# A change to a kernel

A Trainium2 kernel in raw Bass. Each change is traced through the code before it is run; then its result is given, and at the end why.

## The inputs

From the reference program:

~~~python
kernel_name = 'mk_conv_seq_d1_conv_nhwc192_r2_188ace'
~~~

The reference program's inputs, by name, type and shape:

~~~text
x: float32 [8, 64, 64, 96]
L0_conv_u_w: float32 [288, 96]
L0_conv_u_b: float32 [288]
L0_conv_v_w: float32 [288, 96]
L0_conv_v_b: float32 [288]
L0_conv_o_w: float32 [96, 288]
L0_conv_o_b: float32 [96]
L0_conv_rpe1_pos_w: float32 [256, 1]
L0_conv_rpe1_pos_b: float32 [256]
L0_conv_rpe1_lw: float32 [3, 256, 256]
L0_conv_rpe1_lb: float32 [3, 256]
L0_conv_rpe1_out_w: float32 [288, 256]
L0_conv_rpe1_out_b: float32 [288]
L0_conv_rpe2_pos_w: float32 [256, 1]
L0_conv_rpe2_pos_b: float32 [256]
L0_conv_rpe2_lw: float32 [3, 256, 256]
L0_conv_rpe2_lb: float32 [3, 256]
L0_conv_rpe2_out_w: float32 [288, 256]
L0_conv_rpe2_out_b: float32 [288]
~~~

## The kernel

This version passes the check below. Parts that the changes do not touch are left out, as marked.

~~~python
import itertools
import concourse.bass as bass
from concourse import mybir
from contextlib import ExitStack
IMAGES, HEIGHT, WIDTH, E = 8, 64, 64, 96
D = 288
RPE, LAYERS = 256, 3
EPS = 1e-8
P = 128
H = P // 2
NB = 4
STEPS = HEIGHT // 2
HALVES = IMAGES // NB
ALL_STEPS = HALVES * STEPS
KE = E + 1
NCH = D // E
UNIT = 8
UNITS = D // UNIT
RC = RPE // P
TOK = NB * P
CH = 4
CHUNKS = STEPS // CH
PAIRS = 4
STAGES = 3
EARLY = 256
ROOT_GUESS = 0x1FBD1DF5
def tno_kernel(nc, x, x_eT, u_wT, u_b, v_wT, v_b, o_wT, o_b, pos_w, pos_b, lwT, lb, out_wT, out_b, out):
    f32, f32r, i32 = mybir.dt.float32, mybir.dt.float32r, mybir.dt.int32
    ALU, ACT, AX = mybir.AluOpType, mybir.ActivationFunctionType, mybir.AxisListType
    ctx = ExitStack()
    with ctx:
        base = -(-nc.sbuf_base // 32) * 32
        def place(name, shape, offset, dtype=f32):
            return nc.alloc_sbuf_tensor_at(name, shape, dtype, offset=base + offset)
        V_BYTES = STEPS * D * NB * 4
        v = place("v", [P, STEPS * NB, D], 0)
        w_raw = place("w_raw", [KE, 2, D], 0)
        x_all = place("x_all", [P, STEPS, NB, E], V_BYTES - STEPS * NB * E * 4)
        R0 = 79104
        r_lw = place("r_lw", [P, 2, LAYERS, RC, RPE], R0)
        r_ow = place("r_ow", [P, 2, RC, D], R0 + 12288)
        r_ob = place("r_ob", [1, 2, D], R0 + 16896)
        V = V_BYTES
        U_BYTES = D * NB * 4
        u_in = place("u_in", [P, CH, NB, D], V)
        x_e = place("x_e", [E, 2, TOK], V + 18432)
        x_e1 = place("x_e1", [E, CH, TOK], V + 18432)
        XHL = [22528, 28160]
        xh = [place(f"xh{k}", [KE, TOK], V + XHL[k], f32r) for k in range(2)]
        xl = [place(f"xl{k}", [KE, TOK], V + XHL[k] + 2048, f32r) for k in range(2)]
        xa = [place(f"xa{k}", [P, NB, E], V + (26624, 49152)[k]) for k in range(2)]
        u_out = place("u_out", [P, NB, D], V + 32256)
        g = place("g", [KE, 2, NCH, TOK], V + 36864, f32r)
        g1 = [place(f"g1{k}", [KE, 2, NCH, TOK], V + 26624 + 12288 * k, f32r) for k in range(2)]
        x_n = place("x_n", [P, CH * NB, E], V + 18432)
        stage = [place(f"stage{k}", [P, 2, H, UNIT], V + U_BYTES * (2, 3, 1)[k]) for k in range(STAGES)]
        toepA = [place(f"toepA{k}", [P, UNIT, P], V + (50688, 40960)[k]) for k in range(2)]
        toepB = [place(f"toepB{k}", [P, UNIT, P], V + (28160, 32256)[k]) for k in range(2)]
        vt = [place(f"vt{k}", [P, UNIT, P], V + (36864, 45056)[k]) for k in range(2)]
        r_h = place("r_h", [P, 2, RC, P], V + 36864)
        r_sq = place("r_sq", [P, 2, RC, P], V + 38912)
        r_in = place("r_in", [P, 2, RC, P], V + 40960)
        x_sq = place("x_sq", [P, CH * NB, E], V + 43008)
        r_a = place("r_a", [P, 2, D], V + 50688)
        r_diag = place("r_diag", [P, 2, P], V + 52992)
        r_pos = place("r_pos", [P, P], V + 54016)
        r_ones = place("r_ones", [P, P], V + 54528)
        r_posi = place("r_posi", [P, P], V + 55040, i32)
        wo_raw = place("wo_raw", [KE, NCH, E], V + 55552)
        r_pw = place("r_pw", [P, 2, 2, RC], V + 32256)
        r_lb = place("r_lb", [P, 2, LAYERS, RC], V + 32288)
        K = V + 56704
        wv = place("wv", [KE, 2, D], K, f32r)
        wu = place("wu", [KE, 2, D], K + 2304, f32r)
        wo = place("wo", [KE, 2, NCH, E], K + 4608, f32r)
        ident = place("ident", [P, P], K + 6912)
        rn = place("rn", [P, ALL_STEPS * NB], K + 7424)
        n_tmp = place("n_tmp", [P, 3, CH * NB + 2], K + 8448)
        assert base + K + 8672 <= nc.sbuf_usable_end
        ps = ctx.enter_context(nc.psum_tensor("ps", [P, 8, 512], f32))
        X_BANK, O_BANK, Y_BANK = 6, 7, 4
        VT_BANK = 4
        SET_BANK = [0, 2]
        u_dram = nc.dram_tensor("u_dram", (HALVES, STEPS, P, D * NB), f32, kind="Internal").ap()
        a_dram = nc.dram_tensor("a_dram", (2, UNITS, P, UNIT), f32, kind="Internal").ap()
        def sem(name):
            return ctx.enter_context(nc.semaphore(name))
        x_all_loaded = sem("x_all_loaded")
        weights_loaded, wo_loaded, wo_split = sem("weights_loaded"), sem("wo_loaded"), sem("wo_split")
        w_split = sem("w_split")
        pos_loaded, rpe_loaded = sem("pos_loaded"), sem("rpe_loaded")
        zeroed, consts_ready, positions = sem("zeroed"), sem("consts_ready"), sem("positions")
# ... lines 93 to 96 left out
        xn_loaded, squared, norms_summed, norms_ready = (
            sem("xn_loaded"), sem("squared"), sem("norms_summed"), sem("norms_ready"))
# ... lines 99 to 101 left out
        projected, silu_done = sem("projected"), sem("silu_done")
        rows_set, g_rows_set = sem("rows_set"), sem("g_rows_set")
        ua_stored = [sem(f"ua_stored{k}") for k in range(2)]
        ub_stored = sem("ub_stored")
        u_loaded = [sem(f"u_loaded{k}") for k in range(CH)]
        ug_part, ug_ready, y_transposed = sem("ug_part"), sem("ug_ready"), sem("y_transposed")
        gh_ready, gl_ready = sem("gh_ready"), sem("gl_ready")
        o_projected, o_ready = sem("o_projected"), sem("o_ready")
        xe_loaded = [[sem(f"xe_loaded{h}{k}") for k in range((2, CH)[h])] for h in range(2)]
        o_stored = [[sem(f"o_stored{h}{k}") for k in range((2, CH)[h])] for h in range(2)]
        stage_loaded = [sem(f"stage_loaded{k}") for k in range(STAGES)]
        toepA_ready, toepB_ready = sem("toepA_ready"), sem("toepB_ready")
        vt_transposed, vt_ready = sem("vt_transposed"), sem("vt_ready")
        toep_zeroed = sem("toep_zeroed")
        columns_done, conv_done, conv_out = sem("columns_done"), sem("conv_done"), sem("conv_out")
        def wait(engine, semaphore, count):
            if isinstance(count, int) and count <= 0:
                return
            engine.wait_ge(semaphore, count)
        def chunks(engine, body, alone=1, after=None, tail=2):
            for c in range(alone):
                body(c, c == 0, False)
            if after:
                after()
            with engine.Fori(alone, CHUNKS - tail) as c:
                body(c, False, False)
            for c in range(CHUNKS - tail, CHUNKS):
                body(c, False, c == CHUNKS - 1)
        def conv_through(engine, half, unit):
            engine.wait_ge(conv_out, UNITS * half + unit + 1)
        block = ctx.enter_context(nc.Block())
        @block.sync
        def _(sp):
            def rows_of(half, step, steps, i):
                j, first = step // (STEPS // 2), STEPS * half + 2 * (step % (STEPS // 2))
                return x[first:first + 2 * steps].rearrange("s (q c) (j i e) -> j i c (s q) e", q=2, j=2, i=2)[j, i]
            def tokens_of(array, half, step):
                j, first = step // (STEPS // 2), STEPS * half + 2 * (step % (STEPS // 2))
                return array[first:first + 2].rearrange("s e (j m) -> j e s m", j=2)[j]
            def load_x_all(c):
                wait(sp, x_all_loaded, 32 * c)
                for i in range(2):
                    sp.dma_start(x_all[H * i:H * i + H, CH * c:CH * (c + 1)].rearrange("p s n e -> p (s n) e"),
                                 rows_of(0, CH * c, CH, i)).then_inc(x_all_loaded, 16)
            load_x_all(0)
            sp.dma_start(r_pw[:, 0], pos_w).then_inc(pos_loaded, 16)
            sp.dma_start(r_pw[:, 1], pos_b).then_inc(pos_loaded, 16)
            sp.dma_start(w_raw[0:E, 0], v_wT).then_inc(weights_loaded, 16)
            sp.dma_start(w_raw[E:KE, 0], v_b).then_inc(weights_loaded, 16)
            sp.dma_start(w_raw[0:E, 1], u_wT).then_inc(weights_loaded, 16)
            sp.dma_start(w_raw[E:KE, 1], u_b).then_inc(weights_loaded, 16)
            load_x_all(1)
            sp.dma_start(r_lb[:], lb).then_inc(rpe_loaded, 16)
            for n in range(2):
                sp.dma_start(r_lw[:, n], lwT[n].rearrange("l (c p) o -> p l c o", p=P)).then_inc(rpe_loaded, 16)
# ... lines 157 to 161 left out
            def store_a():
                sp.wait_ge(a_ready, 2)
                for n in range(2):
                    sp.dma_start(a_dram[n].rearrange("u k c -> k u c"),
                                 r_a[:, n].rearrange("p (u c) -> p u c", c=UNIT)).then_inc(a_stored, 16)
            def load_norms(j):
                sp.wait_ge(norms_summed, CHUNKS + j)
                for i in range(2):
                    sp.dma_start(x_n[H * i:H * i + H], rows_of(1, CH * j, CH, i)).then_inc(xn_loaded, 16)
            def load_xa(t, r):
                for i in range(2):
                    sp.dma_start(xa[r % 2][H * i:H * i + H], rows_of(1, t, 1, i)).then_inc(xa_loaded[r % 2], 16)
            def load_u(half, t, r):
                sp.dma_start(u_in[:, r % CH].rearrange("p n c -> p (n c)"),
                             u_dram[half, bass.ds(t, 1)].rearrange("s p m -> p (s m)")).then_inc(u_loaded[r % CH], 16)
            def store_u(half, t, source, stored):
                sp.wait_ge(silu_done, PAIRS * (STEPS * half + t) + PAIRS)
                sp.dma_start(u_dram[half, bass.ds(t, 1)].rearrange("s p m -> p (s m)"),
                             source.rearrange("p n c -> p (n c)")).then_inc(stored, 16)
            def load_xe(half, t, r):
                k = r % (2, CH)[half]
                sp.dma_start((x_e, x_e1)[half][:, k].rearrange("e (s m) -> e s m", s=2), tokens_of(x_eT, half, t)
                             ).then_inc(xe_loaded[half][k], 16)
            def store_out(half, t, r):
                k = r % (2, CH)[half]
                sp.wait_ge(o_ready, STEPS * half + t + 1)
                sp.dma_start(tokens_of(out, half, t), (x_e, x_e1)[half][:, k].rearrange("e (s m) -> e s m", s=2)
                             ).then_inc(o_stored[half][k], 16)
            def load_stage(half, n):
                k = n % STAGES
                if n >= STAGES:
                    sp.wait_ge(toepA_ready, 2 * (UNITS * half + n - STAGES + 1))
                    sp.wait_ge(toepB_ready, 2 * (UNITS * half + n - STAGES + 1))
                src = a_dram[0, n]
                runs = bass.AP(src.tensor, src.offset, [[UNIT, H], [UNITS * P * UNIT, 2], [1, H * UNIT]])
                for i in range(2):
                    sp.dma_start(stage[k][H * i:H * i + H].rearrange("p a k c -> p a (k c)"), runs
                                 ).then_inc(stage_loaded[k], 16)
            def after_networks():
                store_a()
                sp.wait_ge(a_stored, 32)
                load_stage(0, 0)
                load_stage(0, 1)
            def phase_a(c, first, last):
                if c + 3 < CHUNKS:
                    load_x_all(c + 3)
                for r in range(CH):
                    store_u(0, CH * c + r, u_in[:, r % 2], ua_stored[r % 2])
            for c in range(CHUNKS):
                if c == LAYERS + 1:
                    after_networks()
                phase_a(c, c == 0, c == CHUNKS - 1)
            def phase_c(half):
                if half == 0:
                    sp.wait_ge(ua_stored[1], 16 * (STEPS // 2))
                    load_norms(0)
                load_stage(half, 2)
                for n in range(STAGES, UNITS):
                    load_stage(half, n)
                    if half == 0 and n % 4 == 2 and n // 4 < CHUNKS:
                        load_norms(n // 4)
                    if n == 24:
                        if half == 0:
                            sp.wait_ge(ua_stored[0], 16 * (STEPS // 2))
                            load_xa(0, 0)
                            load_xa(1, 1)
                        else:
                            sp.wait_ge(ub_stored, 16 * STEPS)
                        load_u(half, 0, 0)
                if half:
                    for k in range(2):
                        sp.wait_ge(o_stored[0][k], 16 * (STEPS // 2))
                else:
                    sp.wait_ge(norms_summed, 2 * CHUNKS)
                for k in range((2, CH)[half]):
                    load_xe(half, k, k)
                for k in (2, 3, 1):
                    n = UNITS - STAGES + (2, 3, 1).index(k)
                    sp.wait_ge(toepA_ready, 2 * (UNITS * half + n + 1))
                    sp.wait_ge(toepB_ready, 2 * (UNITS * half + n + 1))
                    load_u(half, k, k)
            def phase_b0():
                sp.wait_ge(x_transposed, STEPS + 1)
                load_xa(2, 2)
                def body(c, first, last):
                    for r in range(CH):
                        t = CH * c + r
                        if not (first and r == 0) and not (last and r > 0):
                            sp.wait_ge(y_transposed, NCH * t)
                            load_u(0, t + 3, r + 3)
                        if t + 3 < STEPS:
                            sp.wait_ge(x_transposed, STEPS + t + 2)
                            load_xa(t + 3, r + 1)
                        if not first or r >= 2:
                            sp.wait_ge(o_stored[0][r % 2], 32 * c + 16 * (r // 2))
                            load_xe(0, t, r)
                        if not (first and r == 0):
                            store_out(0, t - 1, r + 1)
                        if t == STEPS - 1:
                            for n in range(2):
                                sp.wait_ge(y_transposed, NCH * (t + n))
                                load_stage(1, n)
                        store_u(1, t, u_out, ub_stored)
                for c in range(CHUNKS):
                    body(c, c == 0, c == CHUNKS - 1)
                store_out(0, STEPS - 1, STEPS - 1)
            def phase_b1():
                def body(c, first, last):
                    for r in range(CH):
                        t = CH * c + r
                        if not (first and r == 0) and not (last and r > 0):
                            sp.wait_ge(y_transposed, NCH * STEPS + NCH * t)
                            load_u(1, t + 3, r + 3)
                        if not (first and r < CH - 1) and not (last and r == CH - 1):
                            up = (r + 1) // CH
                            sp.wait_ge(o_stored[1][(r + 1) % CH], 16 * c + 16 * up)
                            load_xe(1, t + 1, r + 1)
                        if not first or r >= 2:
                            store_out(1, t - 2, r + 2)
# ... lines 281 to 288 left out
            for k in range(2):
                sp.wait_ge(o_stored[0][k], 16 * (STEPS // 2))
            for k in range(CH):
                sp.wait_ge(o_stored[1][k], 16 * (STEPS // CH))
        @block.gpsimd
        def _(pool):
            nc.gpsimd.memset(ident[:], 0.0).then_inc(zeroed, 1)
            nc.gpsimd.memset(r_ones[:], 1.0).then_inc(zeroed, 1)
            pool.wait_ge(zeroed, 2)
            nc.gpsimd.affine_select(out=ident[:], in_=ident[:], compare_op=ALU.not_equal, fill=1.0, base=0,
                                    pattern=[[-1, P]], channel_multiplier=1).then_inc(consts_ready, 1)
            nc.gpsimd.iota(r_posi[:], pattern=[[-1, P]], base=WIDTH - 1, channel_multiplier=0).then_inc(positions, 1)
            pool.wait_ge(positions, 1)
            nc.gpsimd.tensor_copy(r_pos[:], r_posi[:]).then_inc(positions, 1)
            def scale(xs, source, r):
                factor = rn[:, bass.ds(xs * NB, NB)].unsqueeze(2).to_broadcast([P, NB, E])
                nc.gpsimd.tensor_tensor(out=xa[r % 2][:], in0=source, in1=factor, op=ALU.mult).then_inc(x_scaled, 1)
            def scale_a0(t, c, r):
                pool.wait_ge(norms_ready, c + 1)
                wait(pool, x_transposed, t - 1)
                scale(t, x_all[:, bass.ds(t, 1)].rearrange("p s n e -> p (s n) e"), r)
            def scale_a1(t, loads, chunk, r):
                pool.wait_ge(norms_ready, CHUNKS + chunk + 1)
                pool.wait_ge(xa_loaded[r % 2], 32 * loads)
                scale(STEPS + t, xa[r % 2][:], r)
            def square(source, target):
                nc.gpsimd.tensor_tensor(out=target, in0=source, in1=source, op=ALU.mult).then_inc(squared, 1)
            def square_a0(c, r):
                if r == 0:
                    pool.wait_ge(x_all_loaded, 32 * (c + 1))
                    wait(pool, norms_summed, c)
                square(x_all[:, bass.ds(CH * c + r, 1)].rearrange("p s n e -> p (s n) e"),
                       x_sq[:, NB * r:NB * (r + 1)])
            def square_a1(j):
                pool.wait_ge(xn_loaded, 32 * (j + 1))
                square(x_n[:], x_n[:])
            for r in range(2):
# ... lines 326 to 328 left out
            def phase_a(c, first, last):
                for r in range(CH):
                    scale_a0(CH * c + r, c, r)
                    if first and r == 0:
                        square_a0(1, CH - 2)
                        square_a0(1, CH - 1)
                    if not (isinstance(c, int) and c >= CHUNKS - 2):
                        for k in ((), (0,), (1,), (2, 3))[r]:
                            square_a0(c + 2, k)
            chunks(pool, phase_a)
            def zero(tile, count):
                for k in range(2):
                    nc.gpsimd.memset(tile[H * k:H * k + H, :, H - H * k:P - H * k], 0.0).then_inc(toep_zeroed, 1)
                    pool.wait_ge(toep_zeroed, count + k + 1)
            pool.wait_ge(a_stored, 32)
            zero(toepA[0], 0)
            pool.wait_ge(norms_summed, CHUNKS)
            pool.wait_ge(x_scaled, STEPS)
            zero(toepA[1], 2)
            zero(toepB[1], 4)
            pool.wait_ge(projected, PAIRS * STEPS)
            zero(toepB[0], 6)
            for j in range(CHUNKS):
                square_a1(j)
            for t in range(2):
                scale_a1(t, 1, 0, t)
            def gate(half, t, r, loads, start=0, end=D):
                pool.wait_ge(u_loaded[r % CH], 16 * CHUNKS * half + 16 * loads)
                tile = u_in[:, r % CH, :, start:end]
                return nc.gpsimd.tensor_tensor(
                    out=tile, in0=tile, in1=v[:, bass.ds(t * NB, NB), start:end], op=ALU.mult)
            def open_b(half):
                conv_through(pool, half, EARLY // UNIT - 1)
                gate(half, 0, 0, 1, 0, EARLY).then_inc(ug_part, 1)
                conv_through(pool, half, UNITS - 1)
                pool.wait_ge(ug_part, half + 1)
                gate(half, 0, 0, 1, EARLY, D).then_inc(ug_ready, 1)
            open_b(0)
            def body0(c, first, last):
                for r in range(CH):
                    t = CH * c + r
                    if not (last and r == CH - 1):
                        gate(0, t + 1, r + 1, c + 1 + (r + 1) // CH).then_inc(ug_ready, 1)
                    if not (last and r >= CH - 2):
                        scale_a1(t + 2, 2 * c + (r // 2 + 2), c + (r + 2) // CH, r)
            chunks(pool, body0)
            pool.wait_ge(projected, 2 * PAIRS * STEPS)
            zero(toepB[0], 8)
            pool.wait_ge(o_projected, STEPS)
            zero(toepA[1], 10)
            pool.wait_ge(ub_stored, 16 * STEPS)
            zero(toepB[1], 12)
            open_b(1)
            def body1(c, first, last):
                for r in range(CH):
                    if not (last and r == CH - 1):
                        gate(1, CH * c + (r + 1), r + 1, c + 1 + (r + 1) // CH).then_inc(ug_ready, 1)
            chunks(pool, body1)
        @block.scalar
        def _(act):
            def high_x(xs, r, bank=X_BANK):
                act.wait_ge(x_transposed, xs + 1)
                wait(act, projected, PAIRS * (xs - 1))
                nc.scalar.copy(xh[r % 2][0:E], ps[0:E, bank]).then_inc(xh_ready, 1)
            def silu(xs, pair, target):
                act.wait_ge(projected, PAIRS * xs + (pair + 1))
                b = 2 * (pair % 2)
                nc.scalar.activation(target, ps[:, b:b + 2, 0:D], ACT.Silu).then_inc(silu_done, 1)
            def silu_v(half, t, pair):
                if half:
                    act.wait_ge(ug_ready, t + 1)
                silu(STEPS * half + t, pair, v[:, bass.ds(t * NB + 2 * pair, 2)])
            def silu_u(half, t, pair, tile, stored, count):
                wait(act, stored, count)
                silu(STEPS * half + t, 2 + pair, tile[:, 2 * pair:2 * pair + 2])
            def high_g(m, k, bank, tile, free):
                act.wait_ge(y_transposed, NCH * m + (k + 1))
                wait(act, o_projected, free)
                nc.scalar.copy(tile[0:E, 0, k], ps[0:E, bank]).then_inc(gh_ready, 1)
            high_x(0, 0)
            def phase_a(c, first, last):
                for r in range(CH):
                    t = CH * c + r
                    if not (last and r == CH - 1):
                        high_x(t + 1, r + 1)
                    for pair in range(2):
                        silu_v(0, t, pair)
                    for pair in range(2):
                        silu_u(0, t, pair, u_in[:, r % 2], ua_stored[r % 2], 32 * c + 16 * (r // 2))
            chunks(act, phase_a)
            def phase_c(half):
                def evacuate_vt(n):
                    N = UNITS * half + n
                    act.wait_ge(vt_transposed, N + 1)
                    wait(act, conv_done, N - 1)
                    nc.scalar.copy(vt[n % 2][:], ps[:, VT_BANK:VT_BANK + 2].rearrange("p b (c m) -> p (b c) m", m=P)
                                   ).then_inc(vt_ready, 1)
                def evacuate_y(n):
                    act.wait_ge(conv_done, UNITS * half + n + 1)
                    bank = SET_BANK[n % 2]
                    nc.scalar.copy(v[:, :, UNIT * n:UNIT * n + UNIT],
                                   ps[:, bank:bank + 2].rearrange("p b (c m) -> p m (b c)", m=P)).then_inc(conv_out, 1)
                evacuate_vt(0)
                for n in range(UNITS):
                    if n + 1 < UNITS:
                        evacuate_vt(n + 1)
                    elif half == 0:
                        high_x(STEPS, 0)
                    evacuate_y(n)
            def body0(c, first, last):
                for r in range(CH):
                    t = CH * c + r
                    start = first and r == 0
                    if not start and not (last and r == CH - 1):
                        high_x(STEPS + t + 1, r + 1)
                    banks = [Y_BANK + (NCH * r + k) % 2 for k in range(NCH)]
                    if start:
                        for pair in range(2):
                            silu_v(1, t, pair)
                    for k in range(2):
                        high_g(t, k, banks[k], g, t)
                    if not start:
                        for pair in range(2):
                            silu_v(1, t, pair)
                    high_g(t, 2, banks[2], g, t)
                    for pair in range(2):
                        silu_u(1, t, pair, u_out, ub_stored, 16 * t)
                    if start:
                        high_x(STEPS + 1, 1)
            def body1(c, first, last):
                for r in range(CH):
                    t = CH * c + r
                    for k in range(NCH):
                        high_g(STEPS + t, k, NCH * (r % 2) + k, g1[r % 2], 0 if first and r < 2 else STEPS + t - 1)
# ... lines 463 to 467 left out
        def _(dve):
            links = [0]
            def link(instruction):
                links[0] += 1
                instruction.then_inc(dve_chain, 1)
                dve.wait_ge(dve_chain, links[0])
            def inverse(total, root, inv):
                ts, stt = nc.vector.tensor_scalar, nc.vector.scalar_tensor_tensor
                steps = [lambda: ts(root.bitcast(i32), total.bitcast(i32), 1, None, ALU.logical_shift_right),
                         lambda: ts(root.bitcast(i32), root.bitcast(i32), float(ROOT_GUESS), None, ALU.add)]
                for _ in range(3):
                    steps += [lambda: nc.vector.reciprocal(inv, root),
                              lambda: stt(out=inv, in0=inv, scalar=0.5, in1=total, op0=ALU.mult, op1=ALU.mult),
                              lambda: stt(out=root, in0=root, scalar=0.5, in1=inv, op0=ALU.mult, op1=ALU.add)]
                return steps + [lambda: ts(root, root, EPS, None, ALU.add)]
            def set_x_rows(k):
                nc.vector.memset(xh[k][E:KE].bitcast(f32), 1.0).then_inc(rows_set, 1)
                nc.vector.memset(xl[k][E:KE].bitcast(f32), 0.0).then_inc(rows_set, 1)
            for k in range(2):
                set_x_rows(k)
            dve.wait_ge(x_all_loaded, 32)
            for r in (2, 3):
                nc.vector.tensor_tensor(out=x_sq[:, NB * r:NB * (r + 1)], in0=x_all[:, r], in1=x_all[:, r],
                                        op=ALU.mult).then_inc(squared, 1)
            dve.wait_ge(pos_loaded, 2 * 16)
            dve.wait_ge(positions, 2)
            for n in range(2):
                for c in range(RC):
# ... lines 496 to 498 left out
            def norms(first_step, steps, batch, layer=None):
# ... lines 500 to 506 left out
                def piece(k):
                    if k == 0:
                        dve.wait_ge(norms_summed, batch + 1)
                        if layer is not None:
                            dve.wait_ge(rpe_summed, layer + 1)
                            nc.vector.tensor_scalar(total[:, cols:wide], ps[:, 7, 0:2 * P:P], 1.0 / RPE, None, ALU.mult)
                    else:
                        dve.wait_ge(norm_chain, links * batch + k)
                    small[k]().then_inc(norm_chain if k < links else norms_ready, 1)
                    if k == links and layer is not None:
                        link(nc.vector.reciprocal(inv[:, cols:wide], root[:, cols:wide]))
# ... lines 518 to 521 left out
            def sum_squares(steps, x2, batch, squares):
                dve.wait_ge(squared, squares)
                nc.vector.reduce_sum(n_tmp[:, 0, 0:steps * NB], x2, axis=AX.X).then_inc(norms_summed, 1)
            def sum_a0(c):
                sum_squares(CH, x_sq[:], c, CH * (c + 1))
            def sum_a1(j):
                sum_squares(CH, x_n[:], CHUNKS + j, CH * CHUNKS + j + 1)
            def norms_a0(c, layer=None):
                return norms(CH * c, CH, c, layer)
            def norms_a1(j):
                return norms(STEPS + CH * j, CH, CHUNKS + j)
            def run(pieces):
                for piece in pieces:
                    piece()
            def rpe_square():
                nc.vector.tensor_tensor(out=r_sq[:], in0=r_h[:], in1=r_h[:], op=ALU.mult).then_inc(rpe_squared, 1)
            def rpe_norm(layer):
                dve.wait_ge(rpe_spread, layer + 1)
                for c in range(RC):
                    nc.vector.scalar_tensor_tensor(out=r_in[:, :, c], in0=r_h[:, :, c], scalar=0.0,
                                                   in1=ps[:, 4, 0:2 * P].rearrange("p (n k) -> p n k", n=2),
                                                   op0=ALU.max, op1=ALU.mult).then_inc(rpe_normed, 1)
            def rpe_finish(layer):
                if layer == 0:
                    dve.wait_ge(rpe_loaded, 7 * 16)
                dve.wait_ge(rpe_layer, layer + 1)
                for n in range(2):
                    if layer == LAYERS:
# ... lines 550 to 558 left out
            def low_x(xs, r, bank=X_BANK):
                dve.wait_ge(xh_ready, xs + 1)
                nc.vector.tensor_tensor(out=xl[r % 2][0:E], in0=ps[0:E, bank], in1=xh[r % 2][0:E].bitcast(f32),
                                        op=ALU.subtract).then_inc(xl_ready, 1)
            sum_a0(0)
            run(norms_a0(0))
            rpe_square()
            dve.wait_ge(weights_loaded, 4 * 16)
            for n, w in enumerate((wv, wu)):
                nc.vector.tensor_copy(w[:, 0], w_raw[:, n]).then_inc(w_split, 1)
                dve.wait_ge(w_split, 2 * n + 1)
                nc.vector.tensor_tensor(out=w[:, 1], in0=w_raw[:, n], in1=w[:, 0].bitcast(f32), op=ALU.subtract
                                        ).then_inc(w_split, 1)
            low_x(0, 0)
            def phase_a(c, first, last):
                networks = isinstance(c, int) and c <= LAYERS
                for r in range(CH):
                    if not (last and r == CH - 1):
                        low_x(CH * c + (r + 1), r + 1)
                    if r == 0 and not last:
                        pieces = norms_a0(c + 1, c if networks else None)
                    if r < 2 and not last:
                        half_way = len(pieces) // 2
                        run(pieces[half_way * r:half_way * (r + 1)])
                    if networks and r == 2:
                        rpe_norm(c)
                    if networks and r == 3:
                        rpe_finish(c)
                    if r == 3 and not (isinstance(c, int) and c >= CHUNKS - 2):
                        sum_a0(c + 2)
            sum_a0(1)
            chunks(dve, phase_a, LAYERS + 1)
            dve.wait_ge(wo_loaded, 2 * 16)
            for n, (w, raw) in enumerate(((wo[0:E], wo_raw[0:E]), (wo[E:KE, :, 0:1], wo_raw[E:KE, 0:1]))):
                nc.vector.tensor_copy(w[:, 0], raw).then_inc(wo_split, 1)
                dve.wait_ge(wo_split, 2 * n + 1)
                nc.vector.tensor_tensor(out=w[:, 1], in0=raw, in1=w[:, 0].bitcast(f32), op=ALU.subtract).then_inc(wo_split, 1)
            def phase_c(half):
                def toeplitz(axis, n):
                    N = UNITS * half + n
                    dve.wait_ge(stage_loaded[n % STAGES], 32 * ((UNITS // STAGES) * half + n // STAGES + 1))
                    for k in range(2):
                        rows = slice(H * k, H * k + H)
                        nc.vector.tensor_copy(
                            (toepA, toepB)[axis][n % 2][rows, :, rows],
                            stage[n % STAGES][rows, axis].rearrange("p k c -> p c k")[:, :, ::-1]
                        ).then_inc((toepA_ready, toepB_ready)[axis], 1)
                toeplitz(0, 0)
                if half:
                    add_x(0, STEPS - 1, STEPS - 1, 16 * (STEPS // 2))
                dve.wait_ge(projected, PAIRS * STEPS * (half + 1))
                toeplitz(1, 0)
                if half:
                    dve.wait_ge(o_projected, STEPS)
                toeplitz(0, 1)
                if half:
                    dve.wait_ge(ub_stored, 16 * STEPS)
                toeplitz(1, 1)
                for n in range(UNITS):
                    if n + 2 < UNITS:
                        dve.wait_ge(columns_done, UNITS * half + n + 1)
                        toeplitz(0, n + 2)
                    if half == 0 and n % 4 == 0 and n // 4 < CHUNKS:
                        sum_a1(n // 4)
                        pieces = iter(norms_a1(n // 4))
                    if half == 0:
                        run(itertools.islice(pieces, 4))
                    if n + 2 < UNITS:
                        dve.wait_ge(conv_done, UNITS * half + n + 1)
                        toeplitz(1, n + 2)
                if half == 0:
                    set_x_rows(0)
                    low_x(STEPS, 0)
            def set_rows(half, tiles):
                dve.wait_ge(conv_done, UNITS * (half + 1))
                for tile in tiles:
                    for k, value in enumerate((1.0, 0.0)):
                        nc.vector.memset(tile[E:KE, k, 0].bitcast(f32), value).then_inc(g_rows_set, 1)
            def low_g(m, k, bank, tile):
                dve.wait_ge(gh_ready, NCH * m + (k + 1))
                nc.vector.tensor_tensor(out=tile[0:E, 1, k], in0=ps[0:E, bank], in1=tile[0:E, 0, k].bitcast(f32),
                                        op=ALU.subtract).then_inc(gl_ready, 1)
            def add_x(half, t, r, loads):
                k = r % (2, CH)[half]
                tile = (x_e, x_e1)[half][:, k]
                dve.wait_ge(xe_loaded[half][k], loads)
                dve.wait_ge(o_projected, STEPS * half + t + 1)
                bank = O_BANK if half == 0 else 6 + r % 2
                nc.vector.tensor_tensor(out=tile, in0=ps[0:E, bank], in1=tile, op=ALU.add).then_inc(o_ready, 1)
            def body0(c, first, last):
                for r in range(CH):
                    t = CH * c + r
                    start = first and r == 0
                    if not start and not (last and r == CH - 1):
                        low_x(STEPS + t + 1, r + 1)
                    banks = [Y_BANK + (NCH * r + k) % 2 for k in range(NCH)]
                    low_g(t, 0, banks[0], g)
                    low_g(t, 1, banks[1], g)
                    if not start:
                        add_x(0, t - 1, r + 1, 32 * c + 16 * ((r - 1) // 2) + 16)
                    low_g(t, 2, banks[2], g)
                    if start:
                        low_x(STEPS + 1, 1)
            def body1(c, first, last):
                for r in range(CH):
                    t = CH * c + r
                    if not first or r >= 2:
                        add_x(1, t - 2, r + 2, 16 * c + (16 if r >= 2 else 0))
                    for k in range(NCH):
                        low_g(STEPS + t, k, NCH * (r % 2) + k, g1[r % 2])
# ... lines 669 to 678 left out
        def _(pe):
            def rpe_part(layer, r):
# ... lines 681 to 696 left out
                elif r == 3:
                    pe.wait_ge(rpe_normed, RC * (layer + 1))
                    for n in range(2):
                        if layer < LAYERS:
# ... lines 701 to 711 left out
            SPLIT = ((0, 0), (1, 0), (0, 1))
            def transpose_x(xs, r, bank=X_BANK):
                pe.wait_ge(x_scaled, xs + 1)
                wait(pe, xl_ready, xs)
                for n in range(NB):
                    last = nc.tensor.transpose(ps[0:E, bank, n * P:(n + 1) * P], xa[r % 2][:, n], ident[:])
                last.then_inc(x_transposed, 1)
            def project(xs, r, pair):
                pe.wait_ge(xl_ready, xs + 1)
                wait(pe, silu_done, PAIRS * xs + (pair - 1))
                w = (wv, wu)[pair // 2]
                for n in range(2 * (pair % 2), 2 * (pair % 2) + 2):
# ... lines 724 to 727 left out
            def transpose_g(half, t, r, k, bank, free):
                m = STEPS * half + t
                pe.wait_ge(ug_ready, m + 1)
                wait(pe, gl_ready, free)
                columns = ps[0:E, bank].rearrange("p (s i q c) -> p s q i c", s=2, i=2, q=2)
                for n in range(NB):
                    last = nc.tensor.transpose(columns[:, n // 2, n % 2], u_in[:, r % CH, n, k * E:(k + 1) * E], ident[:])
                last.then_inc(y_transposed, 1)
            def project_out(m, tile, bank, free, which=range(NCH)):
                for k in which:
                    if k == 0:
                        wait(pe, o_ready, free)
                    pe.wait_ge(gl_ready, NCH * m + (k + 1))
                    rows = KE if k == 0 else E
                    for s, (gp, wp) in enumerate(SPLIT):
# ... lines 743 to 750 left out
            def phase_a(c, first, last):
                for r in range(CH):
                    t = CH * c + r
                    if not (last and r == CH - 1):
                        transpose_x(t + 1, r + 1)
                    if isinstance(c, int) and c <= LAYERS:
                        rpe_part(c, r)
                    for pair in range(PAIRS):
                        project(t, r, pair)
            chunks(pe, phase_a, LAYERS + 1)
            def phase_c(half):
                def transpose_v(n):
                    N = UNITS * half + n
                    wait(pe, vt_ready, N)
                    for c in range(UNIT):
                        last = nc.tensor.transpose(ps[:, VT_BANK + c // NB, (c % NB) * P:(c % NB + 1) * P],
                                                   v[:, :, UNIT * n + c], ident[:])
                    last.then_inc(vt_transposed, 1)
                def zeroed_for(n):
                    return ((2, 8), (4, 6)) if half == 0 else ((2, 10), (12, 14))
                def along_columns(n):
                    N = UNITS * half + n
                    if n < 2:
                        pe.wait_ge(toep_zeroed, zeroed_for(n)[n][0])
                    pe.wait_ge(toepA_ready, 2 * (N + 1))
                    if n >= 2:
                        conv_through(pe, half, n - 2)
                    for c in range(UNIT):
                        last = nc.tensor.matmul(ps[:, SET_BANK[n % 2] + c // NB, (c % NB) * P:(c % NB + 1) * P],
                                                toepA[n % 2][:, c], v[:, :, UNIT * n + c],
                                                start=(c % NB == 0), stop=False, skip_group_check=True)
                    last.then_inc(columns_done, 1)
                def along_rows(n):
                    N = UNITS * half + n
                    if n < 2:
                        pe.wait_ge(toep_zeroed, zeroed_for(n)[n][1])
                    pe.wait_ge(vt_ready, N + 1)
                    pe.wait_ge(toepB_ready, 2 * (N + 1))
                    for c in range(UNIT):
                        last = nc.tensor.matmul(ps[:, SET_BANK[n % 2] + c // NB, (c % NB) * P:(c % NB + 1) * P],
                                                vt[n % 2][:, c], toepB[n % 2][:, c],
                                                start=False, stop=True, skip_group_check=True)
                    last.then_inc(conv_done, 1)
                pe.wait_ge(silu_done, PAIRS * STEPS * (half + 1) - 2)
                transpose_v(0)
                for n in range(UNITS):
                    if n < 2:
                        pe.wait_ge(silu_done, PAIRS * STEPS * (half + 1) - 1 + n)
                    along_columns(n)
                    if n + 1 < UNITS:
                        transpose_v(n + 1)
                    elif half == 0:
                        transpose_x(STEPS, 0)
                    along_rows(n)
            def body0(c, first, last):
                for r in range(CH):
                    t = CH * c + r
                    xs = STEPS + t
                    start = first and r == 0
                    banks = [Y_BANK + (NCH * r + k) % 2 for k in range(NCH)]
                    if start:
                        pe.wait_ge(rows_set, 6)
                        for pair in range(2):
                            conv_through(pe, 0, UNITS - 2 + pair)
                            project(xs, r, pair)
                    elif not (last and r == CH - 1):
                        transpose_x(xs + 1, r + 1)
                    for k in range(2):
                        transpose_g(0, t, r, k, banks[k], 0 if start else NCH * t + (k - 1))
                    if not start:
                        if first and r == 1:
                            pe.wait_ge(rows_set, 8)
                        for pair in range(2):
                            project(xs, r, pair)
                    transpose_g(0, t, r, 2, banks[2], NCH * t + 1)
                    project(xs, r, 2)
                    if start:
                        pe.wait_ge(g_rows_set, 2)
                    project_out(t, g, O_BANK, t, range(2))
                    project(xs, r, 3)
                    project_out(t, g, O_BANK, t, (2,))
                    if start:
                        transpose_x(xs + 1, 1)
# ... lines 834 to 849 left out
def kernel(**inputs):
# ... lines 851 to 870 left out
    for name, a in arrays.items():
        a = _np.ascontiguousarray(a)
        ins[f"in_{name}"] = a
        args.append(nc.dram_tensor(f"in_{name}", a.shape, _mybir.dt.from_np(a.dtype), kind="ExternalInput").ap())
    args.append(nc.dram_tensor("out_0", (ALL_STEPS, E, TOK), _mybir.dt.float32, kind="ExternalOutput").ap())
# ... lines 876 to 880 left out
~~~

## The check

Each version is built for the chip and then run in the instruction-level simulator with its race detector on. The run must end, and the outputs must be finite and agree with the reference within bounds. A version can fail by a data race, a semaphore race, a deadlock, NaN or inf, wrong values, a read of memory that it has not written, or a refusal by the build. The simulator fills memory that was never written with NaN and refuses most reads of bytes that still belong to an earlier tile.

## Change 1, to the kernel above

~~~diff
--- before.py
+++ after.py
@@ -45,17 +45,18 @@
         u_in = place("u_in", [P, CH, NB, D], V)
         x_e = place("x_e", [E, 2, TOK], V + 18432)
         x_e1 = place("x_e1", [E, CH, TOK], V + 18432)
-        XHL = [22528, 28160]
+        XHL = [22528, 32768]
         xh = [place(f"xh{k}", [KE, TOK], V + XHL[k], f32r) for k in range(2)]
         xl = [place(f"xl{k}", [KE, TOK], V + XHL[k] + 2048, f32r) for k in range(2)]
         xa = [place(f"xa{k}", [P, NB, E], V + (26624, 49152)[k]) for k in range(2)]
-        u_out = place("u_out", [P, NB, D], V + 32256)
+        u_out = place("u_out", [P, NB, D], V + 28160)
         g = place("g", [KE, 2, NCH, TOK], V + 36864, f32r)
         g1 = [place(f"g1{k}", [KE, 2, NCH, TOK], V + 26624 + 12288 * k, f32r) for k in range(2)]
-        x_n = place("x_n", [P, CH * NB, E], V + 18432)
-        stage = [place(f"stage{k}", [P, 2, H, UNIT], V + U_BYTES * (2, 3, 1)[k]) for k in range(STAGES)]
+        x_n = place("x_n", [P, CH * NB, E], V + 22528)
+        stage = [place(f"stage{k}", [P, 2, H, UNIT], V + U_BYTES * k) for k in range(STAGES)]
         toepA = [place(f"toepA{k}", [P, UNIT, P], V + (50688, 40960)[k]) for k in range(2)]
-        toepB = [place(f"toepB{k}", [P, UNIT, P], V + (28160, 32256)[k]) for k in range(2)]
+        toepB = [place(f"toepB{k}", [P, UNIT, P], V + (32768, 28672)[k]) for k in range(2)]
+        vc = [place(f"vc{k}", [P, UNIT, P], V + (13824, 18432)[k]) for k in range(2)]
         vt = [place(f"vt{k}", [P, UNIT, P], V + (36864, 45056)[k]) for k in range(2)]
         r_h = place("r_h", [P, 2, RC, P], V + 36864)
         r_sq = place("r_sq", [P, 2, RC, P], V + 38912)
@@ -67,8 +68,8 @@
         r_ones = place("r_ones", [P, P], V + 54528)
         r_posi = place("r_posi", [P, P], V + 55040, i32)
         wo_raw = place("wo_raw", [KE, NCH, E], V + 55552)
-        r_pw = place("r_pw", [P, 2, 2, RC], V + 32256)
-        r_lb = place("r_lb", [P, 2, LAYERS, RC], V + 32288)
+        r_pw = place("r_pw", [P, 2, 2, RC], V + 18432)
+        r_lb = place("r_lb", [P, 2, LAYERS, RC], V + 18464)
         K = V + 56704
         wv = place("wv", [KE, 2, D], K, f32r)
         wu = place("wu", [KE, 2, D], K + 2304, f32r)
@@ -77,6 +78,8 @@
         rn = place("rn", [P, ALL_STEPS * NB], K + 7424)
         n_tmp = place("n_tmp", [P, 3, CH * NB + 2], K + 8448)
         assert base + K + 8672 <= nc.sbuf_usable_end
+        def u_tile(half, r):
+            return u_out if half or r % 2 else u_in[:, 2]
         ps = ctx.enter_context(nc.psum_tensor("ps", [P, 8, 512], f32))
         X_BANK, O_BANK, Y_BANK = 6, 7, 4
         VT_BANK = 4
@@ -111,7 +114,7 @@
         o_stored = [[sem(f"o_stored{h}{k}") for k in range((2, CH)[h])] for h in range(2)]
         stage_loaded = [sem(f"stage_loaded{k}") for k in range(STAGES)]
         toepA_ready, toepB_ready = sem("toepA_ready"), sem("toepB_ready")
-        vt_transposed, vt_ready = sem("vt_transposed"), sem("vt_ready")
+        vc_ready, vt_transposed, vt_ready = sem("vc_ready"), sem("vt_transposed"), sem("vt_ready")
         toep_zeroed = sem("toep_zeroed")
         columns_done, conv_done, conv_out = sem("columns_done"), sem("conv_done"), sem("conv_out")
         def wait(engine, semaphore, count):
@@ -200,46 +203,45 @@
             def after_networks():
                 store_a()
                 sp.wait_ge(a_stored, 32)
-                load_stage(0, 0)
-                load_stage(0, 1)
+                for n in range(2):
+                    load_stage(0, n)
             def phase_a(c, first, last):
                 if c + 3 < CHUNKS:
                     load_x_all(c + 3)
                 for r in range(CH):
-                    store_u(0, CH * c + r, u_in[:, r % 2], ua_stored[r % 2])
+                    store_u(0, CH * c + r, u_tile(0, r), ua_stored[r % 2])
             for c in range(CHUNKS):
                 if c == LAYERS + 1:
                     after_networks()
                 phase_a(c, c == 0, c == CHUNKS - 1)
             def phase_c(half):
                 if half == 0:
-                    sp.wait_ge(ua_stored[1], 16 * (STEPS // 2))
+                    sp.wait_ge(ua_stored[0], 16 * (STEPS // 2))
                     load_norms(0)
-                load_stage(half, 2)
+                    load_stage(0, 2)
                 for n in range(STAGES, UNITS):
                     load_stage(half, n)
                     if half == 0 and n % 4 == 2 and n // 4 < CHUNKS:
                         load_norms(n // 4)
-                    if n == 24:
-                        if half == 0:
-                            sp.wait_ge(ua_stored[0], 16 * (STEPS // 2))
-                            load_xa(0, 0)
-                            load_xa(1, 1)
+                if half == 0:
+                    sp.wait_ge(norms_summed, 2 * CHUNKS)
+                    load_xa(0, 0)
+                    load_xa(1, 1)
+                for k in range(STAGES):
+                    n = UNITS - STAGES + k
+                    sp.wait_ge(toepA_ready, 2 * (UNITS * half + n + 1))
+                    sp.wait_ge(toepB_ready, 2 * (UNITS * half + n + 1))
+                    if k == 0:
+                        if half:
+                            sp.wait_ge(ub_stored, 16 * STEPS)
                         else:
-                            sp.wait_ge(ub_stored, 16 * STEPS)
-                        load_u(half, 0, 0)
-                if half:
-                    for k in range(2):
-                        sp.wait_ge(o_stored[0][k], 16 * (STEPS // 2))
-                else:
-                    sp.wait_ge(norms_summed, 2 * CHUNKS)
+                            sp.wait_ge(ua_stored[1], 16 * (STEPS // 2))
+                    load_u(half, k, k)
+                sp.wait_ge(columns_done, UNITS * half + UNITS - 1)
+                load_u(half, 3, 3)
+                sp.wait_ge(columns_done, UNITS * half + UNITS)
                 for k in range((2, CH)[half]):
                     load_xe(half, k, k)
-                for k in (2, 3, 1):
-                    n = UNITS - STAGES + (2, 3, 1).index(k)
-                    sp.wait_ge(toepA_ready, 2 * (UNITS * half + n + 1))
-                    sp.wait_ge(toepB_ready, 2 * (UNITS * half + n + 1))
-                    load_u(half, k, k)
             def phase_b0():
                 sp.wait_ge(x_transposed, STEPS + 1)
                 load_xa(2, 2)
@@ -258,8 +260,8 @@
                         if not (first and r == 0):
                             store_out(0, t - 1, r + 1)
                         if t == STEPS - 1:
-                            for n in range(2):
-                                sp.wait_ge(y_transposed, NCH * (t + n))
+                            sp.wait_ge(y_transposed, NCH * t)
+                            for n in range(STAGES):
                                 load_stage(1, n)
                         store_u(1, t, u_out, ub_stored)
                 for c in range(CHUNKS):
@@ -345,9 +347,10 @@
             pool.wait_ge(norms_summed, CHUNKS)
             pool.wait_ge(x_scaled, STEPS)
             zero(toepA[1], 2)
-            zero(toepB[1], 4)
             pool.wait_ge(projected, PAIRS * STEPS)
-            zero(toepB[0], 6)
+            zero(toepB[0], 4)
+            pool.wait_ge(ua_stored[1], 16 * (STEPS // 2))
+            zero(toepB[1], 6)
             for j in range(CHUNKS):
                 square_a1(j)
             for t in range(2):
@@ -414,8 +417,21 @@
                     for pair in range(2):
                         silu_v(0, t, pair)
                     for pair in range(2):
-                        silu_u(0, t, pair, u_in[:, r % 2], ua_stored[r % 2], 32 * c + 16 * (r // 2))
+                        silu_u(0, t, pair, u_tile(0, r), ua_stored[r % 2], 16 * (2 * c + r // 2) if isinstance(c, int) else 32 * c + 16 * (r // 2))
             chunks(act, phase_a)
+            def by_channels(half, n):
+                if n == 0:
+                    act.wait_ge(silu_done, PAIRS * STEPS * (half + 1) - 2)
+                if n < 2 and half:
+                    if n == 0:
+                        act.wait_ge(y_transposed, NCH * STEPS)
+                    else:
+                        for k in range(2):
+                            act.wait_ge(o_stored[0][k], 16 * (STEPS // 2))
+                if n >= 2:
+                    act.wait_ge(columns_done, UNITS * half + n - 1)
+                nc.scalar.copy(vc[n % 2][:], v[:, :, UNIT * n:UNIT * n + UNIT].rearrange("p m c -> p c m")
+                     ).then_inc(vc_ready, 1)
             def phase_c(half):
                 def evacuate_vt(n):
                     N = UNITS * half + n
@@ -428,13 +444,17 @@
                     bank = SET_BANK[n % 2]
                     nc.scalar.copy(v[:, :, UNIT * n:UNIT * n + UNIT],
                                    ps[:, bank:bank + 2].rearrange("p b (c m) -> p m (b c)", m=P)).then_inc(conv_out, 1)
+                by_channels(half, 0)
                 evacuate_vt(0)
                 for n in range(UNITS):
+                    if n:
+                        evacuate_y(n - 1)
                     if n + 1 < UNITS:
+                        by_channels(half, n + 1)
                         evacuate_vt(n + 1)
                     elif half == 0:
                         high_x(STEPS, 0)
-                    evacuate_y(n)
+                evacuate_y(UNITS - 1)
             def body0(c, first, last):
                 for r in range(CH):
                     t = CH * c + r
@@ -613,6 +633,8 @@
                 toeplitz(0, 1)
                 if half:
                     dve.wait_ge(ub_stored, 16 * STEPS)
+                else:
+                    dve.wait_ge(ua_stored[1], 16 * (STEPS // 2))
                 toeplitz(1, 1)
                 for n in range(UNITS):
                     if n + 2 < UNITS:
@@ -767,17 +789,18 @@
                                                    v[:, :, UNIT * n + c], ident[:])
                     last.then_inc(vt_transposed, 1)
                 def zeroed_for(n):
-                    return ((2, 8), (4, 6)) if half == 0 else ((2, 10), (12, 14))
+                    return ((2, 6), (4, 8)) if half == 0 else ((2, 10), (12, 14))
                 def along_columns(n):
                     N = UNITS * half + n
                     if n < 2:
                         pe.wait_ge(toep_zeroed, zeroed_for(n)[n][0])
                     pe.wait_ge(toepA_ready, 2 * (N + 1))
+                    pe.wait_ge(vc_ready, N + 1)
                     if n >= 2:
                         conv_through(pe, half, n - 2)
                     for c in range(UNIT):
                         last = nc.tensor.matmul(ps[:, SET_BANK[n % 2] + c // NB, (c % NB) * P:(c % NB + 1) * P],
-                                                toepA[n % 2][:, c], v[:, :, UNIT * n + c],
+                                                toepA[n % 2][:, c], vc[n % 2][:, c],
                                                 start=(c % NB == 0), stop=False, skip_group_check=True)
                     last.then_inc(columns_done, 1)
                 def along_rows(n):
~~~

### Trace

1. The diff in order.
- Layout: xh1/xl1 move to V+32768 and V+34816, u_out to V+28160, x_n to V+22528. The three stages move to V+0, 4608 and 9216, toepB to V+32768 and 28672. New vc is at V+13824 and 18432. r_pw and r_lb move to V+18432 and 18464.
- `u_tile`: phase a u goes to u_out for odd r and `u_in[:, 2]` for even r. Semaphore vc_ready is added.
- SP: phase_a source changes. phase_c(0) now waits on `ua_stored[0]` before load_norms(0). Stage 2 is loaded there for half 0 only. xa, u and x_e loads are reordered behind toep, columns_done and norms_summed. phase_b0 preloads three stages.
- Pool: the toepB zeroing order is swapped, with a ua_stored[1] wait.
- ACT: silu_u target, new by_channels, and evacuate_y(n-1) moves into iteration n.
- DVE: a ua_stored[1] wait before toeplitz(1, 1) for half 0.
- PE: new zeroed_for counts, a vc_ready wait, and vc as moving operand.

2. Byte ranges relative to V. u_in slots: 0–4608, 4608–9216, 9216–13824, 13824–18432. x_e: 18432–22528; x_e1: 18432–26624. xh0/xl0: 22528–26624; xh1/xl1: 32768–36864. xa0: 26624–28160. u_out: 28160–32768. g: 36864–49152. x_n: 16·96·4 = 6144 bytes, so 22528–28672. Stages: 0–4096, 4608–8704, 9216–13312. toepB0: 32768–36864; toepB1: 28672–32768. vc0: 13824–17920; vc1: 18432–22528. All stay below K = V+56704, so the total does not grow.

3. Stages against phase a. Do load_stage(0, 0) and load_stage(0, 1), issued during phase a, hit live u tiles? They write below 8704, while the u tiles are at 9216–13824 and 28160–32768. No overlap. Stage 2 writes 9216–13312, the even-step tile. `sp.wait_ge(ua_stored[0], 16 * (STEPS // 2))` is 256 = 16 even steps × 16, so step 30's store has landed before `load_stage(0, 2)`.

4. u reuse in phase a. For t = 0 and 1 the count is 0. For t = 2 it is 16 on ua_stored[0], meaning step 0 is stored. For c=3, r=3 it is 96+16 = 112, seven odd stores before step 15. For step 31 (c=7, r=3) it is 224+16 = 240, fifteen earlier odd stores. Both sides select the same tile through `u_tile(0, r)`, so that reuse is ordered.

5. load_norms(0) writes x_n at 22528–28672 through `sp.dma_start(x_n[H * i:H * i + H], rows_of(1, CH * j, CH, i))`. What lives there at the end of phase a?
- xh0/xl0 and xa0: store_u(0, 31) first waits silu_done 4·31+4 = 128. Every projection has then been evacuated, and the transposes precede the projections on PE. Those readers are done.
- u_out: its first 512 bytes, 28160–28672, lie inside x_n. Step 31 has r = 3, so its tile is u_out and its semaphore is ua_stored[1]. The ACT writes to it are complete through silu_done 128, but the store DMA still has to read it.

6. Does anything order that DMA read before x_n's write? SP's sequence is:
`store_u(0, 31, u_out, ua_stored[1])`, then `wait_ge(ua_stored[0], 256)`, then inside load_norms `wait_ge(norms_summed, CHUNKS + 0)`, then the load.
- ua_stored[0] = 256 counts steps 0, 2, …, 30. It says nothing about step 31.
- norms_summed = 8 is reached by sum_a0(7), which runs at the end of chunk 5 on DVE, long before step 31.
- The last ua_stored[1] wait before it, by ACT for step 31's silu_u, asks only 240, the increments through step 29.
Full completion, 256 on ua_stored[1], is awaited by Pool before zero(toepB[1], 6), by DVE before toeplitz(1, 1), and by SP after the stage loop. None gates load_norms(0), whose first DMA is already issued. The Trainium skill's DMA page says two DMAs on one queue are not ordered and only the full completion semaphore orders them, so sharing the SP queue is no fence. Both accesses cover all partitions: u_out is `[P, NB, D]`, and x_n is written in two halves of 64 partitions. This is an unordered read/write pair over 512 bytes per partition.

7. Could the removed line have supplied this order? The old text waited on `ua_stored[1]`, 256, at this point. The new stage 2 address needs ua_stored[0], and that wait replaced the other instead of joining it. x_n moved from 18432–24576 to a range that reaches past 28160. The overlap and the lost wait both belong to this diff.

8. toepB. toepB0 covers xh1/xl1, and `projected` at 128 guards it on both Pool and DVE. toepB1 covers u_out, guarded by ua_stored[1] at 256, and begins exactly where x_n ends. Zero counts: A0 2, A1 4, B0 6, B1 8. These match ((2, 6), (4, 8)). Half 1 keeps B0 10, A1 12, B1 14 with A0's 2 and ((2, 10), (12, 14)).

9. vc. vc0 is u_in slot 3, unused in phase a. In half 1 it waits y_transposed 96, so all transposes of g are over. vc1 covers x_e; half 1 waits both o_stored[0][k] at 256. For n ≥ 2, columns_done UNITS·half+n-1 means unit n-2's matmuls have finished with the buffer. At the end, load_u slot 3 waits for unit 34 and load_xe for unit 35. The fp32 SBUF copy by ACT is legal, and each PE read has `vc_ready` N+1.

10. Possible cycle between ACT and PE? along_columns(n) needs vc n and conv_out n-2, both issued by ACT in iteration n-1 or before. That iteration's evacuate_y(n-2) needs only conv_done of unit n-2. The vt copy of n+1 needs transpose_v(n+1), which follows along_columns(n). Units 0, 1, 17 and 35 all progress. For half 1, the o_stored wait needs add_x of step 31, which DVE runs after toeplitz(0, 0), whose stage was loaded in phase_b0. No cycle shows.

11. Remaining SP loads. Half 1's three stage loads wait y_transposed 93, steps 0–30, which frees slots 0–2. load_xa(0, 0) waits norms_summed 16, so x_n's last reduction has read its bytes. Some of phase_b1 and of the DVE tail is left out and is not relied on.

12. Weighing. The slots, zero counts and new vc pipeline hold. The fault met first is load_norms(0) overwriting 28160–28672 while the step 31 store may still read u_out, with no semaphore path between them on any schedule. The forecast is a data race at the boundary between phase a and phase c of half 0.

Verdict before the run: it fails with a data race (chance of passing: 5 in 100).

### Result

The version failed with a data race.

~~~text
RaceCondition: Single-core race (core 0)
WRITE(x_n_68) without proper synchronization with prior op READ(u_out_64) that updates ua_stored1 to 256, but this WRITE only waited on ua_stored1 >= 240. Both are SDMA packets (numbered per (queue, engine) ring, over the whole run, in the order their producers registered them): prior is packets on HWDGE queue of SP (qSPDynamicHW) engines 0,1,2,3,4,5,6,7,8,9,10,11,12,13,14,15 (#68 on engine 0); current is packets on HWDGE queue of SP (qSPDynamicHW) engines 0,1,2,3,4,5,6,7,8,9,10,11,12,13,14,15 (#69 on engine 0): the two DMAs spray these bytes over their engines differently (or the simulator do [cut]
Prior Instruction I-210 :  SP DMACopy wait:S[silu_done]>=128 out=[dt.float32@u_dram_set+4571136:[[1152, 128], [1, 1152]]] in=[dt.float32@u_out_64_set:[[1152, 128], [1, 1152]]] queue=qSPDynamicHW mode=Copy oob_is_err=True cce_op=AluOpType.bypass single_packet=False ant_dge_precooked=True  update:S[ua_stored1]+=16
Current Instruction I-213 :  SP DMACopy wait:S[norms_summed]>=8 out=[dt.float32@x_n_68_set:[[1536, 64], [96, 16], [1, 96]]] in=[dt.float32@in_x_set+1572864:[[384, 64], [24576, 16], [1, 96]]] queue=qSPDynamicHW mode=Copy oob_is_err=True cce_op=AluOpType.bypass single_packet=False ant_dge_precooked=False  update:S[xn_loaded]+=16
~~~

## Trying a fix

Step 6 found it: prior I-210 is step 31's store reading u_out, waiting on silu_done>=128; current I-213 is load_norms(0) writing x_n, waiting on norms_summed>=8. ua_stored1 reaches 256, only 240 is covered. The repair must await 256 before that load.

~~~diff
--- before.py
+++ after.py
@@ -218,4 +218,5 @@
                 if half == 0:
                     sp.wait_ge(ua_stored[0], 16 * (STEPS // 2))
+                    sp.wait_ge(ua_stored[1], 16 * (STEPS // 2))
                     load_norms(0)
                     load_stage(0, 2)
~~~

Both semaphores now reach 256 before x_n or stage 2 is written, so all 32 stores have finished reading. The sixteen odd stores are already issued and need nothing later from SP, so no cycle arises and no address moves. Other printed overlaps, toepB1 with u_out and xa0 with x_n, have their waits. The risk is a hidden fault in the new vc buffers, r_lb or left-out lines; a pass is likely. Chance of passing: 86 in 100.

The patched version passed the check.

The pass confirms that awaiting 256 on `ua_stored[1]` before `load_norms(0)` removes the reported race; the patched version was not run on a chip. The patch cures the fault and keeps the new layout and the vc pipeline. `load_stage(0, 2)`, issued after `load_norms(0)`, now also waits for the odd stores, which its own bytes do not need. The later `sp.wait_ge(ua_stored[1], 16 * (STEPS // 2))` in the else branch at `k == 0` becomes redundant and could go.

## Why change 1 failed

The deciding rule is the Trainium skill's DMA page: the full completion semaphore orders DMAs, and nothing orders them across the 16 engines. Within one ring a later write does come after an earlier read, but these two DMAs spray the shared bytes over their engines differently: the store spreads 128 partitions over the 16 engines, and the load that races spreads only 64 partitions over the same 16. Before the change, SP waited for the last odd store at this point, and `x_n`, ending at V+24576, was clear of every u tile. Without that wait a chip could store x values in `u_dram` (not run).

The trace in hindsight. The forecast was right. Step 6 decided it, and step 7 rightly tied the overlap and the lost wait to this diff. One side remark is false: step 8, "toepB1 covers u_out". toepB1 is 28672–32768 and u_out is 28160–32768, so the first 512 bytes lie outside it, and those are the racing bytes. Step 6's remark that one queue gives no order is too broad for a write after a read in one ring, but it does hold across engines. Step 9 does not ask whether vc1 in half 0 overwrites `r_pw` and `r_lb` at 18432 and 18464 while they are needed; their readers are in left-out lines, so the printed code cannot settle it, and the patched version keeps that layout and passes.

To carry over. When a buffer moves, or a wait on one of two alternating store semaphores is swapped for the other, recompute the byte ranges and check that something orders the last store still reading an overlapped tile before the new write, such as a wait that counts that store.
